# A change to a kernel

A Trainium2 kernel in raw Bass. Each change is traced through the code before it is run; then its result is given, and at the end why.

## The inputs

The reference program's inputs, by name, type and shape:

~~~text
L0_attn_x: float32 [2, 1024, 128]
L0_attn_W_qkv: float32 [128, 384]
L0_attn_b_qkv: float32 [384]
L0_attn_W_proj: float32 [128, 128]
L0_attn_b_proj: float32 [128]
L0_ffn_gate_w: float32 [128, 16]
L0_ffn_gate_b: float32 [16]
L0_ffn_shared_wg: float32 [128, 64]
L0_ffn_shared_wu: float32 [128, 64]
L0_ffn_shared_wd: float32 [64, 128]
L0_ffn_experts_wg: float32 [16, 128, 64]
L0_ffn_experts_wu: float32 [16, 128, 64]
L0_ffn_experts_wd: float32 [16, 64, 128]
~~~

## The kernel

This version passes the check below. Parts that the changes do not touch are left out, as marked.

~~~python
from contextlib import ExitStack
import concourse.bass as bass
import numpy as np
from concourse import mybir
F32 = mybir.dt.float32
F32R = mybir.dt.float32r
BF16 = mybir.dt.bfloat16
ALU = mybir.AluOpType
ACT = mybir.ActivationFunctionType
AX_X = mybir.AxisListType.X
P = 128
B, T, C = 2, 1024, 128
H = 16
DH = C // H
NT = B * T // P
TB = T // P
E = 16
I = 64
NCH = E // 2
SLAB = 512
NS = B * T // SLAB
TPS = SLAB // P
EPS = 1e-5
GH = 4
NG = B * H // GH
# ... lines 26 to 36 left out
def bf16_parts(a):
    parts, rest = [], np.asarray(a, np.float64)
    for _ in range(3):
        p = rest.astype(mybir.dt.np(BF16))
        parts.append(p)
        rest = rest - p.astype(np.float64)
    return parts
def constants():
# ... lines 45 to 53 left out
    for h in range(H):
        for p, part in enumerate(bf16_parts(sl[h] * coef)):
            q[p * TB:(p + 1) * TB, h] = part
        for p, part in enumerate(bf16_parts(-sl[h] * coef * away)):
            q[(3 + p) * TB:(4 + p) * TB, h] = part
# ... lines 59 to 65 left out
    sel = np.zeros((3, E, NCH, 2, I), bf)
    for e in range(E):
        sel[:, e, e // 2, e % 2, :] = 0.25
    return {
        "identity": np.eye(P, dtype=np.float32),
        "identity_bf": np.eye(P).astype(bf),
        "select": sel.reshape(3 * E, NCH * P),
# ... lines 73 to 83 left out
def allocate(nc, ctx):
    m = Mem()
    def sb(name, cols, dt=F32, rows=P):
        return ctx.enter_context(nc.sbuf_tensor(name, [rows, cols], dt))
    m.x = sb("x", NT * C)[:, :].rearrange("p (n c) -> p n c", n=NT)
    m.q = sb("q_rows", H * T, BF16)
    m.k = sb("k_rows", H * T, BF16)
    m.w_gu = [sb(f"w_gate_up_{k}", (2 * NCH + 1) * P, F32R) for k in ("high", "low")]
    m.w_dn = [sb(f"w_down_{k}", (NCH + 1) * C, F32R) for k in ("high", "low")]
    m.w_gate = sb("w_route_parts", 2 * E, F32R)
    m.select = sb("select_s", NCH * P, BF16)
    m.v = sb("v_all", NG * TB * GH * DH)
    m.y = sb("y_group", T)
    m.vcur = sb("v_group", TB * GH * VW)
    m.ident = sb("identity_s", P)
    m.ident_bf = sb("identity_bf_s", P, BF16)
    m.gate_b = sb("gate_b_s", E)
    m.w_proj = sb("w_proj_s", C)
    m.b_proj = sb("b_proj_s", C)
# ... lines 103 to 112 left out
    m.rows_0 = ctx.enter_context(nc.semaphore("rows_of_group_0"))
    m.rows = ctx.enter_context(nc.semaphore("rows_of_later_groups"))
    m.stored = [ctx.enter_context(nc.semaphore(f"stored_{b}")) for b in range(B)]
# ... lines 116 to 123 left out
def layer_norm(m, x_n, xT, xT_low, sems, with_stats):
    link_sem, var_ready, sd_ready, xn_ready, xt_psum, xt_ready, low_ready = sems
# ... lines 126 to 129 left out
    def on_vector(dve, link, loaded=None):
        if with_stats < NT:
            if loaded is None:
                last = statistics(dve, m, range(with_stats, NT))
            else:
                for s in range(NS):
                    dve.wait_ge(loaded[s], 16)
                    last = statistics(dve, m, range(s * TPS, (s + 1) * TPS))
# ... lines 138 to 141 left out
        dve.tensor_scalar(var_eps, mv[:, :, 1], EPS, None, ALU.add).then_inc(var_ready, 1)
        dve.wait_ge(sd_ready, 1)
        link(dve.reciprocal(r, sd))
        link(dve.tensor_tensor(t, r, r, ALU.mult))
        link(dve.tensor_tensor(sd, t, var_eps, ALU.mult))
        link(dve.tensor_scalar(t, sd, -0.5, 1.5, ALU.mult, ALU.add))
        link(dve.tensor_tensor(sd, t, r, ALU.mult))
        for s in range(NS):
            for n in range(s * TPS, (s + 1) * TPS):
                dve.tensor_scalar(x_n[:, n], m.x[:, n], mv[:, n, 0:1], sd[:, n:n + 1],
# ... lines 152 to 159 stand in the diff
        dve.tensor_tensor(xT_low[:, cols], m.ps[:, s * 512:(s + 1) * 512], xT[:, cols].bitcast(F32),
                          ALU.subtract).then_inc(low_ready, 1)
    def on_scalar(act, after=lambda s: None):
        act.wait_ge(var_ready, 1)
        act.activation(sd, var_eps, ACT.Sqrt).then_inc(sd_ready, 1)
        for s in range(NS):
            act.wait_ge(xt_psum, s + 1)
            act.activation(xT[:, s * SLAB:(s + 1) * SLAB], m.ps[:, s * 512:(s + 1) * 512],
                           ACT.Copy).then_inc(xt_ready, 1)
            after(s)
    def on_tensor(pe, after=lambda s: None):
        for s in range(NS):
            for n in range(s * TPS, (s + 1) * TPS):
                pe.wait_ge(xn_ready, n + 1)
                last = pe.transpose(m.ps[:, n * P:(n + 1) * P], x_n[:, n], m.ident[:, :])
            last.then_inc(xt_psum, 1)
# ... lines 176 to 182 stand in the diff
    def __call__(self, ins):
        self.done += 1
        ins.then_inc(self.sem, 1)
        self.eng.wait_ge(self.sem, self.done)
PARTS2 = ((0, 0), (0, 1), (1, 0))
DOWN_LAG = 2
TURN_AT = 3
def ffn_phase(nc, m, name, d, x_in, x_out, with_stats):
    with ExitStack() as ctx:
        def sem(what):
            return ctx.enter_context(nc.semaphore(f"{name}_{what}"))
        def sb(what, cols, dt=F32):
            return ctx.enter_context(nc.sbuf_tensor(f"{name}_{what}_s", [P, cols], dt))[:, :]
        x_n = sb("x_n", NT * C).rearrange("p (n c) -> p n c", n=NT)
        xT = [sb(f"xT_{k}", NT * P, F32R) for k in ("high", "low")]
        wT = sb("wT", NT * P, BF16)
# ... lines 199 to 204 left out
        wts = sb("wts", NT * E).rearrange("p (n e) -> p n e", n=NT)
        parts = sb("parts", NT * 3 * E, BF16).rearrange("p (n k e) -> p n k e", n=NT, k=3)
        hid = [sb(f"hid{k}", SLAB) for k in range(3)]
        hid_parts = [[sb(f"hid_{k}{c}", SLAB, F32R) for c in range(NCH + 1)] for k in ("high", "low")]
        th = [m.v[:, s * SLAB:(s + 1) * SLAB] for s in range(3)]
        silu = [sb(f"silu{k}", SLAB) for k in range(3)]
        gated = m.vcur[:, 0:SLAB]
        out_sb = m.y[:, 0:SLAB]
        raw_sh, raw_sd, raw_route = m.y[:, 0:2 * I], m.y[:, P:P + C], m.y[:, 2 * P:2 * P + E]
        half_gu = NCH * P
        raws = [(m.v[:, 0:half_gu], m.w_gu, 0, P), (m.v[:, half_gu:2 * half_gu], m.w_gu, half_gu, P),
                (raw_sh, m.w_gu, 2 * half_gu, P), (m.vcur[:, :], m.w_dn, 0, P), (raw_sd, m.w_dn, NCH * C, I)]
        def raw_and_parts(n):
            raw, part, at, rows = raws[n]
            size = raw.shape[-1]
            return raw[0:rows], part[0][0:rows, at:at + size], part[1][0:rows, at:at + size]
        ps = m.ps
        bank = [ps[:, b * 512:(b + 1) * 512] for b in range(8)]
        gate_ps, up_ps, wt_ps = bank[0:2], bank[2:4], bank[4:6]
        shared_ps, out_ps = bank[6], bank[7]
        logit_ps = [bank[b][:, 0:NT * E].rearrange("p (n k e) -> p n k e", n=NT // 2, k=2) for b in (5, 7)]
        wT_ps = shared_ps[0:3 * E].bitcast(BF16)
        halves = [slice(h * NT // 2, (h + 1) * NT // 2) for h in range(2)]
        x_in_s = [sem(f"x_in_{s}") for s in range(NS)]
        const_s, route_s, select_s = sem("const"), sem("route"), sem("select")
        weights_s = [sem(f"weights_{n}") for n in range(len(raws))]
        high_s, low_s = sem("weights_high"), sem("weights_low")
        link_s = sem("link")
        ln = [link_s, sem("var"), sem("sd"), sem("xn"), sem("xt_psum"), sem("xt"), sem("xt_low")]
        xt_ready, xt_low = ln[5], ln[6]
        fill_s = sem("fillers")
        logits_s, z_s, tanh_s, chosen_s = sem("logits"), sem("z"), sem("tanh"), sem("chosen")
        route_link_s, parts_link_s = sem("route_link"), sem("parts_link")
        parts_s, wt_psum_s, wt_s = sem("parts"), sem("wt_psum"), sem("wt")
# ... lines 239 to 245 stand in the diff
        down_s = sem("down")
        sum_s = sem("sum")
# ... lines 248 to 254 stand in the diff
            def _(sp):
                if x_in is not None:
                    for s in range(NS):
                        sp.dma_start(m.x[:, s * TPS:(s + 1) * TPS],
                                     x_in[:, s * TPS:(s + 1) * TPS]).then_inc(x_in_s[s], 16)
                    sp.dma_start(m.ident[:, :], d["identity"]).then_inc(const_s, 16)
                    sp.dma_start(raw_route, d["gate_w"]).then_inc(route_s, 16)
                    sp.dma_start(m.gate_b[:, :], d["gate_b"].partition_broadcast(P)).then_inc(route_s, 16)
                    sp.dma_start(m.ident_bf[:, :], d["identity_bf"]).then_inc(const_s, 16)
                    gate_up = m.v[:, :].rearrange("p (w e i) -> p w e i", w=2, e=E)
                    for w, key in enumerate(("experts_wg", "experts_wu")):
# ... lines 266 to 268 left out
                    sp.dma_start(m.vcur[:, :].rearrange("p (c k) -> p c k", c=NCH),
                                 d["experts_wd"].rearrange("(c e) i d -> (e i) c d", e=2)).then_inc(weights_s[3], 16)
                    sp.dma_start(raw_sd[0:I], d["shared_wd"]).then_inc(weights_s[4], 16)
                    sp.dma_start(m.select[0:3 * E, :], d["select"]).then_inc(select_s, 16)
# ... lines 273 to 276 left out
                if x_out is not None:
                    for s in range(NS):
                        sp.wait_ge(x_s, s + 1)
                        sp.dma_start(x_out[:, s * TPS:(s + 1) * TPS],
                                     m.x[:, s * TPS:(s + 1) * TPS]).then_inc(store_s, 16)
                    sp.wait_ge(store_s, 16 * NS)
            @block.gpsimd
            def _(pool):
# ... lines 285 to 287 left out
                if x_in is not None:
                    pool.wait_ge(high_s, 1)
                    pool.tensor_tensor(m.w_gate[:, E:2 * E], raw_route, m.w_gate[:, 0:E].bitcast(F32),
                                       ALU.subtract).then_inc(low_s, 1)
                    for n in range(len(raws)):
                        raw, high, low = raw_and_parts(n)
                        pool.wait_ge(high_s, n + 2)
                        pool.tensor_tensor(low, raw, high.bitcast(F32), ALU.subtract).then_inc(low_s, 1)
                def weights(h):
                    w, p, rest = wts[:, halves[h]], parts[:, halves[h]], sig[:, halves[h], 0:E]
                    pool.wait_ge(chosen_s, h + 1)
                    link(pool.tensor_tensor(w, w, inv[:, halves[h]].unsqueeze(2).to_broadcast([P, NT // 2, E]),
# ... lines 300 to 302 left out
                    link(pool.tensor_tensor(rest, w, p[:, :, 0], ALU.subtract))
                    pool.tensor_tensor(p[:, :, 2], rest, p[:, :, 1], ALU.subtract).then_inc(parts_s, 1)
                def residual(s):
                    tiles = slice(s * TPS, (s + 1) * TPS)
                    pool.wait_ge(half_s, s + 1)
                    pool.tensor_tensor(m.x[:, tiles], x_n[:, tiles], m.x[:, tiles], ALU.add).then_inc(residual_s, 1)
                def slab(s):
                    first = isinstance(s, int)
                    for c in range(N):
                        n = s * N + c
                        rows = slice(0, P) if c < NCH else slice(0, I)
                        if not first:
                            pool.wait_ge(down_s, n - N + 1)
                        pool.wait_ge(hidh_s, n + 1)
                        pool.tensor_tensor(hid_parts[1][c][rows], hid[c % 3][rows],
                                           hid_parts[0][c][rows].bitcast(F32), ALU.subtract).then_inc(hidl_s, 1)
                        if first and c % 2 == 1:
# ... lines 320 to 323 left out
                with pool.Fori(1, NS) as s:
                    slab(s)
            @block.scalar
            def _(act):
                if x_in is not None:
                    act.wait_ge(route_s, 32)
                    act.activation(m.w_gate[:, 0:E], raw_route, ACT.Copy).then_inc(high_s, 1)
                def high_parts(numbers):
                    for n in numbers if x_in is not None else []:
                        raw, high, _ = raw_and_parts(n)
                        act.wait_ge(weights_s[n], 32 if n == 2 else 16)
                        act.activation(high, raw, ACT.Copy).then_inc(high_s, 1)
                ln_scalar(act, lambda s: high_parts(([0], [1, 2], [3, 4], [])[s]))
                for h in range(2):
                    act.wait_ge(z_s, h + 1)
# ... lines 339 to 345 stand in the diff
                    gate = gate_ps[c % 2] if c < NCH else shared_ps[rows]
                    act.activation(th[c % 3][rows], gate, ACT.Tanh, scale=0.5).then_inc(th_s, 1)
                def high(s, c, first):
                    n = s * N + c
                    rows = slice(0, P) if c < NCH else slice(0, I)
                    if not first:
                        act.wait_ge(down_s, n - N + 1)
                    act.wait_ge(hid_s, n + 1)
                    act.activation(hid_parts[0][c][rows], hid[c % 3][rows], ACT.Copy).then_inc(hidh_s, 1)
                def sum_out(s):
# ... lines 356 to 358 left out
                    act.activation(out_sb, out_ps, ACT.Copy).then_inc(sum_s, 1)
                def slab(s, first, last):
                    for c in range(N):
                        if c + 1 < N:
                            tanh(s, c + 1)
                        elif not last:
                            tanh(s + 1, 0)
                        if c == DOWN_LAG and not first:
                            sum_out(s - 1)
                        if first and c == 0:
                            weights_out(1)
                        high(s, c, first)
                        if first and c % 2 == 1:
                            tiles = slice(c // 2 * TPS, (c // 2 + 1) * TPS)
                            act.activation(x_n[:, tiles], x_n[:, tiles], ACT.Copy, scale=0.5).then_inc(half_s, 1)
# ... lines 374 to 376 left out
                with act.Fori(1, NS - 1) as s:
                    slab(s, False, False)
                slab(NS - 1, False, True)
                sum_out(NS - 1)
            @block.vector
            def _(dve):
                link = Chain(dve, link_s)
                ln_vector(dve, link, x_in_s if x_in is not None else None)
                if x_in is not None:
                    dve.wait_ge(route_s, 32)
                route_link = Chain(dve, route_link_s)
                def logits(h):
                    w = wts[:, halves[h]]
                    dve.wait_ge(logits_s, h + 1)
                    route_link(dve.tensor_tensor(
                        w, logit_ps[h][:, :, 1], m.gate_b[:, :].unsqueeze(1).to_broadcast([P, NT // 2, E]),
                        ALU.add))
                    dve.tensor_tensor(w, w, logit_ps[h][:, :, 0], ALU.add).then_inc(z_s, 1)
                def route(h):
                    tiles = range(NT)[halves[h]]
                    dve.wait_ge(tanh_s, h + 1)
                    route_link(dve.tensor_scalar(sig[:, halves[h], 0:E], wts[:, halves[h]], 0.5, 0.5,
                                                 ALU.mult, ALU.add))
                    for n in tiles:
                        ins = dve.max(top[:, n], sig[:, n, 0:E])
                    route_link(ins)
                    route_link(dve.tensor_copy(two[:, halves[h], 0:2], top[:, halves[h], 0:2]))
                    for n in tiles:
                        ins = dve.match_replace(rep[:, n], two[:, n], sig[:, n], 0.0)
                    route_link(ins)
                    dve.tensor_tensor(wts[:, halves[h]], sig[:, halves[h], 0:E], rep[:, halves[h], 0:E],
                                      ALU.subtract)
                    route_link(dve.tensor_tensor(sums[:, halves[h]], top[:, halves[h], 0],
                                                 top[:, halves[h], 1], ALU.add))
# ... lines 411 to 419 stand in the diff
                    k = base + s * (2 * NCH + 1) + 2 * c
                    dve.wait_ge(th_s, n + 1)
                    shared = c == NCH
                    rows = slice(0, I) if shared else slice(0, P)
                    gate = shared_ps[rows] if shared else gate_ps[c % 2]
                    dve.scalar_tensor_tensor(silu[c % 3][rows], th[c % 3][rows], 1.0, gate,
                                             ALU.add, ALU.mult).then_inc(link_s, 1)
                    dve.wait_ge(link_s, k + 1)
                    if not isinstance(s, int) or n >= 3:
                        dve.wait_ge(hidl_s, n - 2)
                    if shared:
                        dve.scalar_tensor_tensor(hid[c % 3][rows], silu[c % 3][rows], 0.25, shared_ps[I:2 * I],
                                                 ALU.mult, ALU.mult).then_inc(hid_s, 1)
                        return
# ... lines 434 to 439 stand in the diff
                    dve.wait_ge(turned_s, s + 1)
                    xs = m.x[:, bass.ts(s, TPS)]
                    dve.tensor_tensor(xs, shared_ps.rearrange("p (n c) -> p n c", n=TPS), xs,
                                      ALU.add).then_inc(x_s, 1)
                def slab(s):
                    for c in range(N):
                        chunk(s, c)
                        if c == TURN_AT + 2 and not isinstance(s, int):
                            update(s - 1)
                slab(0)
                with dve.Fori(1, NS) as s:
                    slab(s)
                if x_out is None:
                    statistics(dve, m, range((NS - 1) * TPS))
                update(NS - 1)
            @block.tensor
            def _(pe):
                if x_in is not None:
                    pe.wait_ge(const_s, 32)
                def logits(s):
                    if x_in is not None and s == 0:
                        pe.wait_ge(low_s, 1)
                    pe.wait_ge(xt_low, s + 1)
                    for n in range(s * TPS, (s + 1) * TPS):
                        to = logit_ps[n // (NT // 2)][:, n % (NT // 2)]
                        pe.matmul(to.rearrange("p k e -> p (k e)"), xT[0][:, n * P:(n + 1) * P],
                                  m.w_gate[:, :], start=True, stop=False, skip_group_check=True)
                        ins = pe.matmul(to[:, 0], xT[1][:, n * P:(n + 1) * P], m.w_gate[:, 0:E],
                                        start=False, stop=True, skip_group_check=True)
                    if s % 2 == 1:
                        ins.then_inc(logits_s, 1)
                ln_tensor(pe, logits)
# ... lines 472 to 478 stand in the diff
                    ins.then_inc(wt_psum_s, 1)
                def product(out, n_weights, s):
                    for k, (a, b) in enumerate(PARTS2):
                        ins = pe.matmul(out, m.w_gu[a][:, n_weights * P:(n_weights + 1) * P],
                                        xT[b][:, bass.ts(s, SLAB)], start=(k == 0), stop=(k == 2))
                    return ins
                def products(s, c):
                    if c == NCH:
                        product(shared_ps, 2 * NCH, s).then_inc(gate_s, 1)
                        return
                    gate_up(s, c)
# ... lines 490 to 499 stand in the diff
                    pe.wait_ge(hidl_s, s * N + c + 1)
                    rows = slice(0, P) if c < NCH else slice(0, I)
                    for k, (a, b) in enumerate(PARTS2):
                        ins = pe.matmul(out_ps, m.w_dn[a][rows, c * C:(c + 1) * C], hid_parts[b][c][rows],
                                        start=(c == 0 and k == 0), stop=(c == NCH and k == 2),
                                        skip_group_check=True)
                    ins.then_inc(down_s, 1)
                def turn(s):
                    pe.wait_ge(sum_s, s + 1)
                    for j in range(TPS):
                        ins = pe.transpose(shared_ps[:, j * P:(j + 1) * P], out_sb[:, j * P:(j + 1) * P],
                                           m.ident[:, :])
                    ins.then_inc(turned_s, 1)
                def slab(s, first, last):
                    for c in range(N):
                        nxt = c + 2
                        if nxt <= NCH:
# ... lines 517 to 523 stand in the diff
                        elif not last:
                            pe.wait_ge(hid_s, s * N + NCH - 1 + nxt - N)
                            products(s + 1, nxt - N)
                        if c >= DOWN_LAG:
                            if c == DOWN_LAG and not first:
                                pe.wait_ge(sum_s, s)
                            down(s, c - DOWN_LAG)
                        elif not first:
                            down(s - 1, c - DOWN_LAG + N)
                        if c == TURN_AT and not first:
                            turn(s - 1)
                if x_in is not None:
                    pe.wait_ge(low_s, 3)
# ... lines 537 to 540 left out
                pe.wait_ge(wt_s, 1)
# ... lines 542 to 545 left out
                with pe.Fori(1, NS - 1) as s:
                    slab(s, False, False)
                slab(NS - 1, False, True)
                for c in range(N - DOWN_LAG, N):
                    down(NS - 1, c)
                turn(NS - 1)
STORE_INCS = 16 * 7
ROW_INCS = 16 * 2 * len(RUNS)
def store_q(eng, scratch, parts, b, n, done):
    for k in range(3):
        to = scratch[b, 0, k].rearrange("c t -> (c t)").rearrange(
            "(e g n j t) -> n (e g) j t", e=DH, g=H // GH, n=2, j=GH)[n]
# ... lines 558 to 567 stand in the diff
            assert [x[w] for x in SPLIT[lo:hi]] == [first + step * n for n in range(hi - lo)]
            if step:
                source = parts[first:first + hi - lo]
            else:
                source = parts[first].unsqueeze(0).to_broadcast([hi - lo, DH, size])
            eng.dma_start(rows[lo * DH:hi * DH, at:at + size], source).then_inc(done, 16)
def qkv_phase(nc, m, d, scratch, parts):
    with ExitStack() as ctx:
        def sem(what):
            return ctx.enter_context(nc.semaphore(f"qkv_{what}"))
        def sb(what, cols, dt=F32):
            return ctx.enter_context(nc.sbuf_tensor(f"qkv_{what}_s", [P, cols], dt))[:, :]
        x_n = sb("x_n", NT * C).rearrange("p (n c) -> p n c", n=NT)
        xT = sb("xT", NT * P)
        w_qkv = m.vcur[:, 0:3 * C]
        b_v = m.vcur[:, 3 * C:4 * C]
        w_qk = m.vcur[:, 4 * C:6 * C]
        rest = [sb(f"rest{n}", SLAB) for n in range(2 * NS)]
        v = m.v[:, :].rearrange("p (b g t k) -> p b g t k", b=B, g=H // GH, t=TB)
        bank = [m.ps[:, b * 512:(b + 1) * 512] for b in range(8)]
        qk_ps = bank[4:8] + bank[0:4]
        v_ps = bank[4:8]
        link_s = sem("link")
        ln = [link_s, sem("var"), sem("sd"), sem("xn"), sem("xt_psum"), sem("xt"), None]
        xt_ready = ln[5]
        w_s, w_qk_s, qk_s, v_s = sem("weights"), sem("qk_columns"), sem("qk_psum"), sem("v_psum")
        zero_s = sem("zeros")
# ... lines 595 to 603 stand in the diff
        with nc.Block() as block:
            @block.sync
            def _(sp):
                sp.dma_start(w_qkv, d["W_qkv"]).then_inc(w_s, 16)
                sp.dma_start(b_v, d["b_qkv"][2 * C:3 * C].partition_broadcast(P)).then_inc(w_s, 16)
                sp.dma_start(m.b_qk[:, :], d["b_qk"]).then_inc(w_s, 16)
                for h in range(2):
# ... lines 611 to 622 stand in the diff
            def _(act):
# ... lines 624 to 635 stand in the diff
                    pool.memset(table.rearrange("p (k t) -> p k t", t=P)[:, 0::2], 0.0).then_inc(zero_s, 1)
                pool.wait_ge(zero_s, 2)
                pool.wait_ge(w_s, w_incs)
                pool.tensor_copy(w_qk.rearrange("p (w e h) -> p w h e", w=2, e=DH),
                                 w_qkv[:, 0:2 * C].rearrange("p (w h e) -> p w h e", w=2, e=DH)).then_inc(w_qk_s, 1)
                for n, (s, w) in enumerate(order):
                    pool.wait_ge(p2_s, n + 1)
                    pool.tensor_tensor(part(s, w, 2), rest[n], part(s, w, 1), ALU.subtract).then_inc(p3_s, 1)
            @block.vector
            def _(dve):
                link = Chain(dve, link_s)
                ln_vector(dve, link)
                dve.wait_ge(w_s, w_incs)
                def full(n):
                    s, w = order[n]
                    dve.wait_ge(qk_s, n + 1)
                    dve.tensor_scalar(rest[n], qk_ps[n], m.b_qk[:, w:w + 1], SCALE if w == 0 else 1.0,
                                      ALU.add, ALU.mult).then_inc(full_s, 1)
                full(0)
                for n, (s, w) in enumerate(order):
                    if n + 1 < len(order):
                        full(n + 1)
                    dve.wait_ge(p1_s, n + 1)
                    dve.tensor_tensor(rest[n], rest[n], part(s, w, 0), ALU.subtract).then_inc(r1_s, 1)
                for n in range(NT):
                    b, t = divmod(n, TB)
                    if n % TPS == 0:
                        dve.wait_ge(v_s, n // TPS + 1)
                    dve.tensor_tensor(v[:, b, :, t], v_ps[n // TPS][:, n % TPS * P:(n % TPS + 1) * P].rearrange(
                        "p (g k) -> p g k", g=H // GH), b_v.rearrange("p (g k) -> p g k", g=H // GH),
# ... lines 666 to 682 stand in the diff
                    ins = pe.matmul(v_ps[n // TPS][:, n % TPS * P:(n % TPS + 1) * P], xT[:, n * P:(n + 1) * P],
                                    w_qkv[:, 2 * C:3 * C], start=True, stop=True)
                    if n % TPS == TPS - 1:
                        ins.then_inc(v_s, 1)
QUADS = 2 * TB
UNITS = QUADS * GH
TILES = GH * TB
HALF = TILES // 2
AHEAD = TILES // 2 + 6
LAG = 2
# ... lines 693 to 715 left out
BODY_USES = double_uses()
BEFORE_USES = [x for x in BODY_USES if x == ("both", 0) or (x[0] == "tile" and x[1] >= TILES - AHEAD)]
LAST_USES = [x for x in BODY_USES if x not in BEFORE_USES] + [("result", 0), ("result", 1)]
def use(g, what):
    if isinstance(g, int) and g < 0:
        return BEFORE_USES.index(what)
    order = LAST_USES if isinstance(g, int) and g == NG - 1 else BODY_USES
    return g * len(BODY_USES) + len(BEFORE_USES) + order.index(what)
def turn_of(g, what):
    return use(g if isinstance(g, int) else 2, what) % 2
WIDE_FROM = (LAST_TILE[0] + 2) // 2 + 1
def bank_of(last, u):
    first = WIDE_FROM * GH
    if not last or u < first:
        return u % 2, 2
    return u % 4, 2 if u < first + 2 else 4
# ... lines 732 to 739 left out
def attention_phase(nc, m, d, scratch, qk_parts, y_tiles):
    assert len(BODY_USES) % 2 == 0
    with ExitStack() as ctx:
        def sem(what):
            return ctx.enter_context(nc.semaphore(f"att_{what}"))
        def sb(what, cols, dt=F32):
            return ctx.enter_context(nc.sbuf_tensor(f"att_{what}_s", [P, cols], dt))[:, :]
        probs = sb("probs", SLOTS * GH * SLAB).rearrange("p (s j t) -> p s j t", s=SLOTS, j=GH)
        decay_exp = sb("decay_exp", GH * P)
        junk = sb("junk", 4 * P).rearrange("p (n t) -> p n t", n=2)
        v_group = m.vcur[:, :].rearrange("p (t j k) -> p t j k", t=TB, j=GH)
# ... lines 751 to 753 left out
        wide_ps = score_ps + [spare[:, 0:SLAB], spare[:, SLAB:2 * SLAB]]
# ... lines 755 to 771 left out
        vg_s = sem("v_group")
        def q_cols(base, half, j, start, size):
            return bass.ds(base + (half * GH + j) * SLAB + start, size)
        def k_cols(base, j, start, size):
            return bass.ds(base + j * T + start, size)
        def base_of(g):
            return (g & 3) * (GH * T)
        with nc.Block() as block:
            @block.sync
            def _(sp):
                def rows(g, h, body):
                    sp.wait_ge(d_free_s, use(body, ("both", h)) + 1)
                    for k in range(3):
                        sp.dma_start(m.q[ROWS_1 + k:ROWS_1 + k + 1, q_cols(base_of(g), h, 0, 0, GH * SLAB)].rearrange(
# ... lines 786 to 790 left out
                def table_of(name, g):
                    return d[name][:, bass.ds(g * (GH * P), GH * P)]
                sp.dma_start(decay_exp, table_of("decay_exp", 0)).then_inc(exp_table_s, 16)
                load_rows(sp, m, scratch, 0, 1, 1, m.rows)
                load_rows(sp, m, scratch, 0, 2, H // GH - 2, m.rows)
                for n in range(2):
                    store_q(sp, scratch, qk_parts, 1, n, m.stored[1])
                store_k(sp, scratch, qk_parts, 1, m.stored[1])
                rows(0, 0, -1)
                table(0, 1)
                for g in range(NG):
                    if 1 <= g <= NG - H // GH:
                        if g == 1:
                            sp.wait_ge(m.stored[1], STORE_INCS)
                        sp.wait_ge(m.rows, ROW_INCS * (g + 1))
                        sp.wait_ge(score_s, g * UNITS)
                        load_rows(sp, m, scratch, 1, g - 1, 1, m.rows)
                    rows(g, 1, g)
# ... lines 809 to 813 left out
                    rows(g + 1, 0, g)
# ... lines 815 to 817 left out
            def _(pool):
# ... lines 819 to 823 left out
                def split(g, h):
                    top = m.max_a[:, h * HALF:(h + 1) * HALF]
                    rest = m.max_b[:, h * HALF:(h + 1) * HALF]
                    pool.wait_ge(top_s, 2 * g + h + 1)
                    pool.tensor_tensor(parts[:, h, 1], top, parts[:, h, 0], ALU.subtract)
                    pool.tensor_tensor(rest, top, parts[:, h, 0], ALU.subtract).then_inc(link_s, 1)
                    pool.wait_ge(link_s, 2 * g + h + 1)
                    pool.tensor_tensor(parts[:, h, 2], rest, parts[:, h, 1], ALU.subtract).then_inc(parts_s, 1)
                def body(g, first, last):
                    pool.wait_ge(exp_table_s, 16 * (g + 1))
                    for q in range(QUADS):
# ... lines 835 to 838 left out
                        if q == 1:
                            if not first:
                                pool.wait_ge(pv_s, g * QUADS)
                            pool.tensor_copy(v_group[:, :, :, 0:DH], m.v[:, bass.ts(g, TB * GH * DH)].rearrange(
# ... lines 843 to 856 left out
            def _(act):
                def result(g, h):
                    act.wait_ge(pv_s, g * QUADS + (h + 1) * TB)
                    act.activation(m.y[:, h * SLAB:(h + 1) * SLAB], acc_ps[:, h * SLAB:(h + 1) * SLAB],
                                   ACT.Copy).then_inc(y_s, 1)
                def body(g, first, last):
                    for q in range(QUADS):
                        if not first or q >= SLOTS:
# ... lines 865 to 869 left out
                        if q == LAG - 1 and not first:
# ... lines 871 to 879 left out
            def _(dve):
                def tile(g, b):
# ... lines 882 to 891 left out
                    _, (lo, hi), (from_, to) = key_order(i)
# ... lines 893 to 903 left out
                def maxima(g, h, ps):
                    if not (isinstance(g, int) and g == 0 and h == 0):
                        dve.wait_ge(rows_s, 48 * (2 * g + h))
                    return dve.tensor_copy(m.max_rows[0:3 * TILES, :],
                                           ps[0:3 * TILES, SLAB:SLAB + P // 2].bitcast(BF16))
                def result(g, h, ps):
                    ps = ps[:, 0:SLAB].rearrange("p (t j k) -> p t j k", t=TB // 2, j=GH)
                    dve.reciprocal(recip[:, h], ps[:, :, :, DH]).then_inc(recip_s, 1)
                    dve.wait_ge(recip_s, 2 * g + h + 1)
                    to = y_tiles[:, h * TB // 2:(h + 1) * TB // 2, bass.ts(g, GH * DH)].rearrange(
# ... lines 914 to 916 left out
                def body(g, uses, first):
                    for kind, which in uses:
                        if kind == "tile":
                            tile(g, which)
                            if which in LAST_TILE:
                                h = 1 - LAST_TILE.index(which)
                                top(g + 1 - h, h, g)
                            continue
                        u = use(g, (kind, which))
                        dve.wait_ge(d_ready_s, u + 1)
                        dve.wait_ge(d_free_s, u)
                        ps = double[turn_of(g, (kind, which))]
                        if kind == "both":
                            ins = maxima(g + 1 - which, which, ps)
                        if not first or (g == 0 and which == 0):
                            ins = result(g - (which if kind == "both" else 0), which, ps)
# ... lines 933 to 940 left out
                dve.tensor_tensor(m.x, m.x, m.b_proj[:, :].unsqueeze(1).to_broadcast([P, NT, C]), ALU.add)
                body(NG - 1, LAST_USES[-2:], False)
            @block.tensor
            def _(pe):
# ... lines 945 to 948 left out
                def tile(g, b, bank, base):
# ... lines 950 to 953 left out
                    order = key_order(i)[0]
                    half = TB // 2
                    ins = pe.matmul(double[turn_of(g, ("tile", b))][:, bank * SLAB:(bank + 1) * SLAB],
                                    m.q[0:ROWS_1, q_cols(base[ahead], h, j, i % half * P, P)],
                                    m.k[0:ROWS_1, k_cols(base[ahead], j, order[bank * half] * P, SLAB)],
# ... lines 959 to 961 left out
                def both(body, h, with_result):
# ... lines 963 to 966 left out
                    pe.transpose(double[turn_of(body, ("both", h))][0:3 * TILES, SLAB:SLAB + P // 2].bitcast(BF16),
                                 m.max_parts[:, :], m.ident_bf[:, :]).then_inc(d_ready_s, 1)
                def result(g, h, body, what):
                    pe.wait_ge(y_s, 2 * g + h + 1)
                    for t in range(TB // 2):
                        ins = pe.transpose(double[turn_of(body, what)][:, t * P:(t + 1) * P],
                                           m.y[:, h * SLAB + t * P:h * SLAB + (t + 1) * P], m.ident[:, :])
# ... lines 974 to 978 left out
                def scores(g, q, j, base):
# ... lines 980 to 984 left out
                    elif not isinstance(g, int) or g > 0 or u >= 2:
                        pe.wait_ge(exp_s, g * UNITS + u - back + 1)
                    pe.matmul(wide_ps[bank], m.k[0:ROWS_2, k_cols(base, j, s * P, P)],
                              m.q[0:ROWS_2, q_cols(base, n, j, 0, SLAB)],
                              start=True, stop=True).then_inc(score_s, 1)
                def pv(g, q):
# ... lines 991 to 999 left out
                    for j in range(GH):
                        ins = pe.matmul(acc_ps[32 * j:32 * (j + 1), n * SLAB:(n + 1) * SLAB], v_group[:, s, j],
# ... lines 1002 to 1005 left out
                def body(g, uses, first):
                    for q in range(QUADS):
                        if q % 4 == 0:
                            base = [base_of(g + ahead) for ahead in range(2)]
                            if not isinstance(g, int):
                                for k, x in enumerate(base):
# ... lines 1012 to 1015 left out
                        if q == (TILES - AHEAD) // 2 and ("both", 0) in uses:
                            pe.wait_ge(m.rows, ROW_INCS * (2 if first else g))
# ... lines 1018 to 1034 left out
                        elif not first:
                            pv(g - 1, QUADS - LAG + q)
                        for h in range(2):
                            if ("both", h) in uses and LAST_TILE[1 - h] + 2 == 2 * q + 1:
                                both(g, h, not first or h == 0)
                pe.wait_ge(m.bias_loaded, 16 * 2)
                pe.wait_ge(m.rows_0, ROW_INCS)
                for kind, which in BEFORE_USES:
                    if kind == "tile":
                        for bank in range(2):
                            tile(-1, which, bank, (None, base_of(0)))
                    else:
                        both(-1, which, False)
# ... lines 1048 to 1054 left out
def project_phase(nc, m, y):
    with ExitStack() as ctx:
        def sem(what):
            return ctx.enter_context(nc.semaphore(f"proj_{what}"))
        yT = ctx.enter_context(nc.sbuf_tensor("yT_s", [P, NT * P], F32))[:, :]
        turned_s, yt_s, out_s, x_s = sem("turned"), sem("yT"), sem("out"), sem("x")
        with nc.Block() as block:
            @block.scalar
            def _(act):
                for s in range(NS):
                    act.wait_ge(turned_s, s + 1)
                    act.activation(yT[:, s * SLAB:(s + 1) * SLAB], m.ps[:, s * 512:(s + 1) * 512],
                                   ACT.Copy).then_inc(yt_s, 1)
            @block.vector
            def _(dve):
                for s in range(NS):
                    dve.wait_ge(out_s, s + 1)
                    xs = m.x[:, s * TPS:(s + 1) * TPS]
                    dve.tensor_tensor(xs, m.ps[:, (4 + s) * 512:(5 + s) * 512].rearrange("p (n c) -> p n c", n=TPS),
                                      xs, ALU.add).then_inc(x_s, 1)
                    if s > 0:
                        dve.wait_ge(x_s, s)
                        statistics(dve, m, range((s - 1) * TPS, s * TPS))
                dve.wait_ge(x_s, NS)
                statistics(dve, m, range((NS - 1) * TPS, NT))
            @block.tensor
            def _(pe):
                def products(s):
                    pe.wait_ge(yt_s, s + 1)
                    for n in range(s * TPS, (s + 1) * TPS):
                        ins = pe.matmul(m.ps[:, 2048 + n * P:2048 + (n + 1) * P], yT[:, n * P:(n + 1) * P],
                                        m.w_proj[:, :], start=True, stop=True)
                    ins.then_inc(out_s, 1)
                for s in range(NS):
                    for n in range(s * TPS, (s + 1) * TPS):
# ... lines 1090 to 1092 left out
                    if s > 0:
                        products(s - 1)
                products(NS - 1)
def build(nc, d, x_in, out, scratch):
    with ExitStack() as ctx:
        m = allocate(nc, ctx)
        ffn_phase(nc, m, "ffn1", d, x_in, None, 0)
        with (nc.sbuf_tensor("qk_parts", [P, B * 2 * 3 * T], BF16) as parts,
# ... lines 1101 to 1104 left out
            parts = parts[:, :].rearrange("p (b w k t) -> p b w k t", b=B, w=2, k=3)
            qkv_phase(nc, m, d, scratch, parts)
            attention_phase(nc, m, d, scratch, parts, y)
# ... lines 1108 to 1112 left out
def kernel(**inputs):
# ... lines 1114 to 1118 left out
    given["L0_attn_b_qk"] = np.ascontiguousarray(
        given["L0_attn_b_qkv"][:2 * C].reshape(2, H, DH).transpose(2, 1, 0).reshape(C, 2))
# ... lines 1121 to 1125 left out
    out = nc.dram_tensor("out_0_dram", (B, T, C), F32, kind="ExternalOutput").ap()
    tiled = "b (t p) c -> p (b t) c"
    scratch = nc.dram_tensor("parts_dram", (B, 2, 3, C, T), BF16, kind="Internal").ap()
    build(nc, d, d["x"].rearrange(tiled, p=P), out.rearrange(tiled, p=P), scratch)
    r = run_bass_kernel_spmd(nc, [arrays], core_ids=[0])
    return r.results[0]["out_0_dram"]
~~~

## The check

Each version is built for the chip and then run in the instruction-level simulator with its race detector on. The run must end, and the outputs must be finite and agree with the reference within bounds. A version can fail by a data race, a semaphore race, a deadlock, NaN or inf, wrong values, a read of memory that it has not written, or a refusal by the build. The simulator fills memory that was never written with NaN and refuses most reads of bytes that still belong to an earlier tile.

## Change 1, to the kernel above

~~~diff
--- before.py
+++ after.py
@@ -152,8 +152,6 @@
                                   ALU.subtract, ALU.mult).then_inc(xn_ready, 1)
             if xT_low is not None and s > 0:
                 low_on_vector(dve, s - 1)
-        if xT_low is not None:
-            low_on_vector(dve, NS - 1)
     def low_on_vector(dve, s):
         cols = slice(s * SLAB, (s + 1) * SLAB)
         dve.wait_ge(xt_ready, s + 1)
@@ -176,7 +174,7 @@
             if s > 0:
                 after(s - 1)
         after(NS - 1)
-    return on_vector, on_scalar, on_tensor
+    return on_vector, low_on_vector, on_scalar, on_tensor
 class Chain:
     def __init__(self, eng, sem):
         self.eng, self.sem, self.done = eng, sem, 0
@@ -239,7 +237,7 @@
         half_s = sem("half")
         residual_s = sem("residual")
         gate_s = sem("gate")
-        up_s = sem("up")
+        up_s, w_s = sem("up"), sem("w")
         th_s = sem("tanh_gate")
         hid_s = sem("hidden")
         hidh_s, hidl_s = sem("hidden_high"), sem("hidden_low")
@@ -248,7 +246,7 @@
         turned_s = sem("turned")
         x_s = sem("x_new")
         store_s = sem("store")
-        ln_vector, ln_scalar, ln_tensor = layer_norm(m, x_n, xT[0], xT[1], ln, with_stats)
+        ln_vector, ln_low, ln_scalar, ln_tensor = layer_norm(m, x_n, xT[0], xT[1], ln, with_stats)
         N = NCH + 1
         with nc.Block() as block:
             @block.sync
@@ -339,7 +337,9 @@
                     act.activation(wts[:, halves[h]], wts[:, halves[h]], ACT.Tanh, scale=0.5).then_inc(tanh_s, 1)
                 def weights_out(h):
                     act.wait_ge(wt_psum_s, h + 1)
-                    act.activation(wT[0:3 * E, h * 1024:(h + 1) * 1024], wT_ps, ACT.Copy).then_inc(wt_s, 1)
+                    for k in range(2):
+                        act.activation(wT[0:3 * E, (2 * h + k) * SLAB:(2 * h + k + 1) * SLAB],
+                                       wT_ps[:, k * SLAB:(k + 1) * SLAB], ACT.Copy).then_inc(wt_s, 1)
                 def tanh(s, c):
                     act.wait_ge(gate_s, s * N + c + 1)
                     rows = slice(0, P) if c < NCH else slice(0, I)
@@ -411,9 +411,12 @@
                     dve.reciprocal(inv[:, halves[h]], sums[:, halves[h]]).then_inc(chosen_s, 1)
                 dve.wait_ge(fill_s, 1)
                 logits(0)
+                ln_low(dve, NS - 1)
                 route(0)
                 logits(1)
                 route(1)
+                if x_in is not None:
+                    dve.wait_ge(low_s, len(raws) + 1)
                 base = link.done
                 def chunk(s, c):
                     n = s * N + c
@@ -434,6 +437,7 @@
                     dve.wait_ge(up_s, s * NCH + c + 1)
                     dve.tensor_tensor(gated, silu[c % 3], up_ps[c % 2], ALU.mult).then_inc(link_s, 1)
                     dve.wait_ge(link_s, k + 2)
+                    dve.wait_ge(w_s, s * NCH + c + 1)
                     dve.tensor_tensor(hid[c % 3], gated, wt_ps[c % 2], ALU.mult).then_inc(hid_s, 1)
                 def update(s):
                     dve.wait_ge(residual_s, NS)
@@ -472,7 +476,7 @@
                 def turn_weights(h):
                     pe.wait_ge(parts_s, h + 1)
                     if h == 1:
-                        pe.wait_ge(wt_s, 1)
+                        pe.wait_ge(wt_s, 2)
                     for n, tile in enumerate(range(NT)[halves[h]]):
                         ins = pe.transpose(wT_ps[:, n * P:(n + 1) * P],
                                            parts[:, tile].rearrange("p k e -> p (k e)"), m.ident_bf[:, :])
@@ -490,10 +494,10 @@
                     weights(s, c)
                 def gate_up(s, c):
                     product(gate_ps[c % 2], c, s).then_inc(gate_s, 1)
-                    product(up_ps[c % 2], NCH + c, s)
+                    product(up_ps[c % 2], NCH + c, s).then_inc(up_s, 1)
                 def weights(s, c):
                     pe.matmul(wt_ps[c % 2], m.select[0:3 * E, c * P:(c + 1) * P],
-                              wT[0:3 * E, bass.ts(s, SLAB)], start=True, stop=True).then_inc(up_s, 1)
+                              wT[0:3 * E, bass.ts(s, SLAB)], start=True, stop=True).then_inc(w_s, 1)
                 def down(s, c):
                     if x_in is not None and isinstance(s, int) and s == c == 0:
                         pe.wait_ge(low_s, len(raws) + 1)
@@ -517,7 +521,7 @@
                             if nxt < NCH:
                                 pe.wait_ge(hid_s, s * N + nxt - 1)
                             elif first:
-                                pe.wait_ge(wt_s, 2)
+                                pe.wait_ge(wt_s, NS)
                             else:
                                 pe.wait_ge(x_s, s)
                             products(s, nxt)
@@ -558,10 +562,11 @@
         eng.dma_start(to, parts[:, b, 0, k, n * SLAB:(n + 1) * SLAB]).then_inc(done, 16)
 def store_k(eng, scratch, parts, b, done):
     eng.dma_start(scratch[b, 1].rearrange("k c t -> c k t"), parts[:, b, 1]).then_inc(done, 16)
-def load_rows(eng, m, scratch, b, g, groups, done):
+def load_rows(eng, m, scratch, b, g, groups, done, which=(0, 1)):
     size = groups * GH * T
     at = g * GH * T
-    for w, rows in enumerate((m.q, m.k)):
+    for w in which:
+        rows = (m.q, m.k)[w]
         parts = scratch[b, w].rearrange("k (e g) c -> k e (g c)", e=DH)[:, :, at:at + size]
         for lo, hi in RUNS:
             first, step = SPLIT[lo][w], SPLIT[lo + 1][w] - SPLIT[lo][w] if hi - lo > 1 else 1
@@ -595,9 +600,9 @@
         full_s = sem("full")
         p1_s, r1_s, p2_s, p3_s = sem("part1"), sem("rest1"), sem("part2"), sem("part3")
         vdone_s = sem("v_sbuf")
-        ln_vector, ln_scalar, ln_tensor = layer_norm(m, x_n, xT, None, ln, (NS - 1) * TPS)
+        ln_vector, _, ln_scalar, ln_tensor = layer_norm(m, x_n, xT, None, ln, (NS - 1) * TPS)
         w_incs = 16 * 3
-        order = [(s, w) for s in range(NS) for w in range(2)]
+        order = [(s, w) for b in range(B) for w in range(2) for s in (2 * b, 2 * b + 1)]
         def part(s, w, k):
             b, at = s * SLAB // T, s * SLAB % T
             return parts[:, b, w, k, at:at + SLAB]
@@ -611,12 +616,14 @@
                     sp.dma_start(heads_of(m.decay[h]), d["decay"][:, 0:GH * P].rearrange("p (j t) -> p j t", j=GH)
                                  ).then_inc(m.decay_loaded[h], 16)
                 for n in range(2):
-                    sp.wait_ge(p3_s, 2 * n + 1)
+                    sp.wait_ge(p3_s, n + 1)
                     store_q(sp, scratch, parts, 0, n, m.stored[0])
+                sp.wait_ge(m.stored[0], 16 * 6)
+                load_rows(sp, m, scratch, 0, 0, 1, m.rows_0, (0,))
                 sp.wait_ge(p3_s, 4)
                 store_k(sp, scratch, parts, 0, m.stored[0])
                 sp.wait_ge(m.stored[0], STORE_INCS)
-                load_rows(sp, m, scratch, 0, 0, 1, m.rows_0)
+                load_rows(sp, m, scratch, 0, 0, 1, m.rows_0, (1,))
                 sp.dma_start(m.w_proj[:, :], d["W_proj"]).then_inc(m.proj_loaded, 16)
                 sp.dma_start(m.b_proj[:, :], d["b_proj"].partition_broadcast(P)).then_inc(m.proj_loaded, 16)
             @block.scalar
@@ -624,12 +631,20 @@
                 def first(n):
                     act.wait_ge(full_s, n + 1)
                     act.activation(part(*order[n], 0), rest[n], ACT.Copy).then_inc(p1_s, 1)
-                ln_scalar(act, lambda s: first(s - 1) if s in (1, 2) else None)
-                for n, (s, w) in enumerate(order):
-                    if 2 <= n + 1 < len(order):
+                def second(n):
+                    act.wait_ge(r1_s, n + 1)
+                    act.activation(part(*order[n], 1), rest[n], ACT.Copy).then_inc(p2_s, 1)
+                def beside(s):
+                    if s == 1:
+                        first(0)
+                    elif s == 2:
+                        first(1)
+                        second(0)
+                ln_scalar(act, beside)
+                for n in range(1, len(order)):
+                    if n + 1 < len(order):
                         first(n + 1)
-                    act.wait_ge(r1_s, n + 1)
-                    act.activation(part(s, w, 1), rest[n], ACT.Copy).then_inc(p2_s, 1)
+                    second(n)
             @block.gpsimd
             def _(pool):
                 for table in m.decay:
@@ -666,17 +681,17 @@
                         ALU.add).then_inc(vdone_s, 1)
             @block.tensor
             def _(pe):
-                def products(s):
-                    if s == 0:
-                        pe.wait_ge(w_s, w_incs)
-                        pe.wait_ge(w_qk_s, 1)
-                    pe.wait_ge(xt_ready, s + 1 if s < NS // 2 else NS)
-                    for w in range(2):
-                        pe.matmul(qk_ps[2 * s + w], w_qk[:, w * C:(w + 1) * C], xT[:, s * SLAB:(s + 1) * SLAB],
+                def products(numbers):
+                    for n in numbers:
+                        s, w = order[n]
+                        if n == 0:
+                            pe.wait_ge(w_s, w_incs)
+                            pe.wait_ge(w_qk_s, 1)
+                        pe.wait_ge(xt_ready, s + 1 if s < NS // 2 else NS)
+                        pe.matmul(qk_ps[n], w_qk[:, w * C:(w + 1) * C], xT[:, s * SLAB:(s + 1) * SLAB],
                                   start=True, stop=True).then_inc(qk_s, 1)
-                ln_tensor(pe, lambda s: products(s) if s < NS // 2 else None)
-                for s in range(NS // 2, NS):
-                    products(s)
+                ln_tensor(pe, lambda s: products(([0], [1, 2], [3], [])[s]))
+                products(range(2 * B, 4 * B))
                 for n in range(NT):
                     if n % TPS == 0:
                         pe.wait_ge(full_s, n // TPS + 1)
~~~

### Trace

1. Hunks in order.
 - `layer_norm`: the final `low_on_vector(dve, NS - 1)` leaves `on_vector`, and the function returns four closures.
 - ffn: new semaphore `w_s`; unpack becomes four-way.
 - `weights_out`: two 512-column copies out of `wT_ps` (bank 6) into `wT`, each incrementing `wt_s`.
 - DVE: `ln_low(dve, NS - 1)` between `logits(0)` and `route(0)`; a new wait on `low_s`; a wait on `w_s` before `hid`.
 - PE: `turn_weights(1)` waits `wt_s` 2; `up_s` moves to the up product, `w_s` goes to the weight product; the shared product waits `wt_s` NS.
 - `load_rows` gains `which`; qkv gets a new `order`, earlier q stores and row loads, and regrouped ACT and PE work.

2. Names and unpacking. `ln_vector, ln_low, ln_scalar, ln_tensor` and `ln_vector, _, ln_scalar, ln_tensor` both match the new return. `on_vector` still calls `low_on_vector`, defined in the same scope before any call. Closes.

3. The moved subtraction reads bank 3 and `xT[0]` columns 1536:2048. Does the delay create a cycle? `on_vector` still does slabs 0, 1 and 2. DVE `logits(0)` needs `logits_s` 1, set by PE `logits(1)`, which needs `xt_low` 2. PE calls `logits(1)` after the transposes of slab 2, which need `xn_ready` 12; DVE does all normalisations inside `on_vector`. So DVE passes `logits(0)`, then `ln_low` waits `xt_ready` 4. ACT supplies that from `xt_psum` 4, and PE issues those transposes before `logits(2)`. No cycle there. `fill_s` is incremented in omitted lines, so its producer cannot be named; the printed use is a single wait before the routing buffers `sig`, `two` and `rep`.

4. Can PE overwrite bank 3 before the late read? `up_ps[1]` is bank 3. PE enters its later code only after `ln_tensor(pe, logits)`, whose last callback runs `pe.wait_ge(xt_low, s + 1)` with s=3. That wait is met only by the moved instruction's completion. PE's logits for slabs 2 and 3 go to bank 7 while DVE reads banks 5 and 3. ACT's own read of bank 3 finished at `xt_ready` 4. Ordered.

5. `base = link.done`: `low_on_vector` increments `low_ready`, not `link_s`, so the chunk arithmetic `k` is unchanged.

6. Split copy. `wT_ps` is 48 rows by 1024 bf16 in bank 6. h=0 writes columns 0:512 and 512:1024; h=1 writes 1024:1536 and 1536:2048; `wT` has 2048. ACT reads bf16 from PSUM at even starts and writes SBUF, which is legal. After h=0 `wt_s` is 2, after h=1 it is 4.
 The printed `pe.wait_ge(wt_s, 1)` precedes slab 0 weight products, which read only columns 0:512, while ACT may still write 512:1024: disjoint. PE meanwhile writes bank 4 or 5 and ACT reads bank 6.
 Does `turn_weights(1)` overwrite the bank too early? It waits 2, both reads of h=0. The shared product into bank 6 at c=6 (nxt=8) waits 4, both reads of h=1.
 The first slab 1 weight product comes at c=7 (nxt=9), after that wait. Closes.

7. `up_s` and `w_s`. Per slab there are 8 increments of each. Chunk (0,0) waits `up_s` 1 then `w_s` 1; (0,7) waits 8; slab 1 chunk 0 waits 9. The shared chunk returns before either wait and `products` returns before either increment, so counts agree. Slab 3 chunk 7 waits 32, the total.
 The last matmul of the up group (k=2) carries the increment, and the Trainium skill's tensor engine page states that matmuls complete in program order, so all three have landed. `hid` now has its own guard on `wt_ps`.

8. Does `gated` now start too early? It lies in `m.vcur`, the raw down weights of raws[3], read by ACT and Pool. Formerly the combined wait reached through the weight chain. Now `dve.wait_ge(low_s, len(raws) + 1)` waits 6: one for the gate and five raws, the total emitted. Pool's low for n=3 follows ACT's high for n=3 by `high_s` 5. Both reads precede `gated`.
 Could the wait deadlock? ACT's `high_parts` run inside `ln_scalar`, before its waits on `z_s`; Pool's lows depend only on those. No cycle. In the second ffn no raws are loaded and the branch is absent.
 The early ACT writes to `th` in `m.v` depend on `gate_s`, and PE waits `low_s` 3 first (gate, n=0, n=1), covering the whole of `m.v`'s raw columns.

9. Bank reuse under the earlier `up_s`: for nxt=2, PE waits `hid_s` 1, which follows the DVE reads of gate, up and wt bank 0 for chunk 0. For a middle slab the carry waits `hid_s` s*9+8+nxt-9: nxt=9 gives s*9+8, chunk 7's index plus one, stronger than parity 0 requires. `gated` is single, but before its next write DVE waits on `link_s` for the next chunk's `silu`, which it issues after `hid`'s read.

10. qkv `order` becomes (0,0),(1,0),(0,1),(1,1),(2,0),(3,0),(2,1),(3,1). Products 0..3 go to banks 4..7 and 4..7 to banks 0..3. The latter have s≥2 and wait `xt_ready` 4, so ACT's reads of banks 0..3 are over. Products 0, 1, 2, 3 wait `xt_ready` 1, 2, 1, 2. All eight indices are issued once: [0],[1,2],[3], then `range(4, 8)`. `v_ps[i]` still follows `full_s` i+1, the reader of that bank.

11. Does `beside` deadlock? ACT after slab 1 waits `full_s` 1. DVE `full(0)` follows `ln_vector` and `qk_s` 1; PE's product 0 follows the slab 1 transposes and needs `xt_ready` 1, already given. ACT after slab 2 waits `full_s` 2: product 1 follows the slab 2 transposes and needs `xt_ready` 2, already given. Then `second(0)` needs `r1_s` 1: DVE does `full(1)`, then waits `p1_s` 1, already given. ACT then reaches slab 3.
 Middle trip n=3: DVE's `full(4)` needs product 4, needing `xt_ready` 4, complete before ACT's loop. In that loop `first` covers 2..7 and `second` 1..7. Every part is produced in order.

12. Stores. `p3_s` 1 is q slab 0, 2 is q slab 1, 4 is both k slabs, matching the waits. Each `store_q` makes three DMAs, so six give 96. At the wait for 96 no seventh DMA has been issued, so only the full counts meet it; the skill's DMA page says the full increments mean the data landed. The q row load then reads `scratch[0, 0]`, while `store_k` writes `scratch[0, 1]`: disjoint. The k load waits 112.
 The two `load_rows` calls together give `rows_0` 16*2*len(RUNS), the `ROW_INCS` that attention waits for. Default `which` keeps the other calls whole.

13. Weighing. No printed access lost its order. The riskiest is the late bank 3 read, closed by `pe.wait_ge(xt_low, s + 1)`; next is `gated` over the raw weights, closed by the new `low_s` wait. The unseen producer of `fill_s` leaves a small doubt. The forecast is a pass.

Verdict before the run: it passes the check (chance of passing: 89 in 100).

### Result

The version passed the check.

## Why change 1 passed

A near version failed with a data race:

~~~text
RaceCondition: Single-core race (core 0)
WRITE(v_group) without proper synchronization with prior op READ(v_group) which is Pool instruction #12, but this WRITE is only synchronized with Pool instructions through #10.
Prior Instruction I-82 :  PL TensorTensor wait:S[ffn1_weights_high]>=5 out=[dt.float32r@w_down_low_set:[[1152, 128], [1, 1024]]] in=[dt.float32@v_group_set:[[1024, 128], [1, 1024]], dt.float32@w_down_high_set:[[1152, 128], [1, 1024]]] op=AluOpType.subtract  update:S[ffn1_weights_low]++1
[cut]
~~~

From that version to this one:

~~~diff
--- before.py
+++ after.py
@@ -416,4 +416,6 @@
                 logits(1)
                 route(1)
+                if x_in is not None:
+                    dve.wait_ge(low_s, len(raws) + 1)
                 base = link.done
                 def chunk(s, c):
@@ -630,10 +632,18 @@
                     act.wait_ge(full_s, n + 1)
                     act.activation(part(*order[n], 0), rest[n], ACT.Copy).then_inc(p1_s, 1)
-                ln_scalar(act, lambda s: first(s - 1) if s in (1, 2) else None)
-                for n, (s, w) in enumerate(order):
-                    if 2 <= n + 1 < len(order):
+                def second(n):
+                    act.wait_ge(r1_s, n + 1)
+                    act.activation(part(*order[n], 1), rest[n], ACT.Copy).then_inc(p2_s, 1)
+                def beside(s):
+                    if s == 1:
+                        first(0)
+                    elif s == 2:
+                        first(1)
+                        second(0)
+                ln_scalar(act, beside)
+                for n in range(1, len(order)):
+                    if n + 1 < len(order):
                         first(n + 1)
-                    act.wait_ge(r1_s, n + 1)
-                    act.activation(part(s, w, 1), rest[n], ACT.Copy).then_inc(p2_s, 1)
+                    second(n)
             @block.gpsimd
             def _(pool):
~~~

The weak spot is `gated`, which is `m.vcur[:, 0:SLAB]`, the first `SLAB` columns of the raw down weights of `raws[3]`. Moving `up_s` to the up product lets DVE write `gated` before any weight product. The earlier `up_s` came from the weight product, whose operand `wT` comes from Pool's `parts`. Pool computes these after its loop of `low` subtractions, so the old wait covered every raw read. The new one reaches Pool no further than `pe.wait_ge(low_s, 3)`: the gate, n=0 and n=1.

The changed kernel restores the order with `dve.wait_ge(low_s, len(raws) + 1)`, that is 6, all the `low` subtractions. The near version lacks it; the other lines that differ are in `qkv_phase`, outside the phase whose `ffn1` semaphores the message names. Its message names a Pool subtract waiting `ffn1_weights_high>=5` (n=3, since `high_s` is n + 2) that reads `v_group`, with the write ordered only through Pool #10. Counting n=3 as #12 makes #10 n=1, the third increment, in agreement with the PE wait. The writing instruction is cut off; it is likely the first `gated`.

The rule is from the message and the code: a write over bytes that another engine reads needs a wait reaching that read. The skill's overview likewise says that engines synchronize only through semaphores.

The trace in hindsight. The forecast was right. Step 8 decided it: it found the `gated` overlap, the older protection through the weight chain and the wait for 6, which the near version's message confirms. Step 9 is false in "nxt=9 gives s*9+8, chunk 7's index plus one, stronger than parity 0 requires": the code's `s * N + NCH - 1 + nxt - N` gives s*9+7, chunk 6's index plus one, exactly what bank parity 0 needs. The conclusion of that step stands. Step 3 left the producer of `fill_s` open, and step 6 leaned on the order around left-out lines after `pe.wait_ge(wt_s, 1)`; the pass settles both for the simulator. A chip run is not run.

To carry over. When a semaphore increment moves to an earlier instruction, list every read its old wait covered indirectly, above all reads of raw data in a buffer that the waiting engine then overwrites, and find a wait that still reaches each.
